# Earlier prefetch of the second half's first gate and up weight tiles on the sync DMA queue, inside the first down-projection loop

A Trainium2 kernel in raw Bass for eight cores, reviewed for correctness before it was run.

## The reference

~~~python
import numpy as np
import jax
import jax.numpy as jnp
def _softmax(x, axis=-1):
    return jax.nn.softmax(x, axis=axis)
def _gelu(x):
    return jax.nn.gelu(x, approximate=True)
def _silu(x):
    return jax.nn.silu(x)
def _sigmoid(x):
    return jax.nn.sigmoid(x)
def _layernorm(x, axis=-1, eps=1e-5):
    m = jnp.mean(x, axis=axis, keepdims=True)
    v = jnp.var(x, axis=axis, keepdims=True)
    return (x - m) / jnp.sqrt(v + eps)
def _scatter_add(tgt, idx, src, axis=0):
    return tgt.at[idx].add(src)
def _segment_sum(src, seg, n):
    return jax.ops.segment_sum(src, seg, n)
kernel_name = 'mk_prb_d1_jaxref_2048_a9c745'
def setup_inputs(seed: int = 0):
    np.random.seed(seed)
    _w = jnp.asarray
    def _L0_attn_setup():
        import jax, jax.numpy as jnp
        import numpy as np
        N_EMBD = 2048
        N_HEAD = 16
        N_KV_HEAD = 4
        HEAD_DIM = N_EMBD // N_HEAD
        N_REP = N_HEAD // N_KV_HEAD
        ROPE_BASE = 1000000.0
        B, T = (2, 2048)
        def _rotate_half(x):
            x1, x2 = jnp.split(x, 2, axis=-1)
            return jnp.concatenate([-x2, x1], axis=-1)
        def _rope(q, k, t):
            pos = jnp.arange(t, dtype=jnp.float32)
            inv_freq = 1.0 / ROPE_BASE ** (jnp.arange(0, HEAD_DIM, 2, dtype=jnp.float32) / HEAD_DIM)
            ang = pos[:, None] * inv_freq[None, :]
            cos = jnp.concatenate([jnp.cos(ang), jnp.cos(ang)], -1)
            sin = jnp.concatenate([jnp.sin(ang), jnp.sin(ang)], -1)
            cos = cos[None, :, None, :]
            sin = sin[None, :, None, :]
            q = q * cos + _rotate_half(q) * sin
            k = k * cos + _rotate_half(k) * sin
            return (q, k)
        key = jax.random.key(seed)
        ks = jax.random.split(key, 9)
        std = 0.02
        proj_std = 0.02 / np.sqrt(2 * 24)
        return {'x': jax.random.normal(ks[0], (B, T, N_EMBD), dtype=jnp.float32), 'Wq': jax.random.normal(ks[1], (N_EMBD, N_HEAD * HEAD_DIM), dtype=jnp.float32) * std, 'bq': jnp.zeros((N_HEAD * HEAD_DIM,), dtype=jnp.float32), 'Wk': jax.random.normal(ks[2], (N_EMBD, N_KV_HEAD * HEAD_DIM), dtype=jnp.float32) * std, 'bk': jnp.zeros((N_KV_HEAD * HEAD_DIM,), dtype=jnp.float32), 'Wv': jax.random.normal(ks[3], (N_EMBD, N_KV_HEAD * HEAD_DIM), dtype=jnp.float32) * std, 'bv': jnp.zeros((N_KV_HEAD * HEAD_DIM,), dtype=jnp.float32), 'Wo': jax.random.normal(ks[4], (N_EMBD, N_EMBD), dtype=jnp.float32) * proj_std, 'bo': jnp.zeros((N_EMBD,), dtype=jnp.float32)}
    _L0_attn_in = _L0_attn_setup()
    def _L0_ffn_setup():
        import jax, jax.numpy as jnp
        import numpy as np
        DIM = 2048
        HID = 5632
        ZERO_POINT = 128.0
        def _qlinear(x, wq, scale):
            W = (wq.astype(jnp.float32) - ZERO_POINT) * scale[:, None]
            return jnp.einsum('bsd,hd->bsh', x, W)
        key = jax.random.key(seed)
        ks = jax.random.split(key, 7)
        B, S = (4, 2048)
        sg = jax.random.uniform(ks[1], (HID,)) * (0.02 / np.sqrt(DIM)) + 0.0001
        su = jax.random.uniform(ks[3], (HID,)) * (0.02 / np.sqrt(DIM)) + 0.0001
        sd = jax.random.uniform(ks[5], (DIM,)) * (0.02 / np.sqrt(HID)) + 0.0001
        return {'x': jax.random.normal(ks[0], (B, S, DIM), dtype=jnp.float32), 'wq_gate': jax.random.randint(ks[2], (HID, DIM), 0, 256, dtype=jnp.int32), 's_gate': sg, 'wq_up': jax.random.randint(ks[4], (HID, DIM), 0, 256, dtype=jnp.int32), 's_up': su, 'wq_down': jax.random.randint(ks[6], (DIM, HID), 0, 256, dtype=jnp.int32), 's_down': sd}
    _L0_ffn_in = _L0_ffn_setup()
    _d = {
        "L0_attn_x": _L0_attn_in["x"],
        "L0_attn_Wq": _L0_attn_in["Wq"],
        "L0_attn_bq": _L0_attn_in["bq"],
        "L0_attn_Wk": _L0_attn_in["Wk"],
        "L0_attn_bk": _L0_attn_in["bk"],
        "L0_attn_Wv": _L0_attn_in["Wv"],
        "L0_attn_bv": _L0_attn_in["bv"],
        "L0_attn_Wo": _L0_attn_in["Wo"],
        "L0_attn_bo": _L0_attn_in["bo"],
        "L0_ffn_wq_gate": _L0_ffn_in["wq_gate"],
        "L0_ffn_s_gate": _L0_ffn_in["s_gate"],
        "L0_ffn_wq_up": _L0_ffn_in["wq_up"],
        "L0_ffn_s_up": _L0_ffn_in["s_up"],
        "L0_ffn_wq_down": _L0_ffn_in["wq_down"],
        "L0_ffn_s_down": _L0_ffn_in["s_down"],
    }
    _x0 = _d["L0_attn_x"]
    _d["L0_attn_x"] = jax.random.normal(jax.random.fold_in(jax.random.key(seed), 1), (2, 8192, 2048), dtype=_x0.dtype)
    del _x0
    return _d
def reference(L0_attn_x, L0_attn_Wq, L0_attn_bq, L0_attn_Wk, L0_attn_bk, L0_attn_Wv, L0_attn_bv, L0_attn_Wo, L0_attn_bo, L0_ffn_wq_gate, L0_ffn_s_gate, L0_ffn_wq_up, L0_ffn_s_up, L0_ffn_wq_down, L0_ffn_s_down):
    def _L0_attn_ref(x, Wq, bq, Wk, bk, Wv, bv, Wo, bo):
        import jax, jax.numpy as jnp
        import numpy as np
        N_EMBD = 2048
        N_HEAD = 16
        N_KV_HEAD = 4
        HEAD_DIM = N_EMBD // N_HEAD
        N_REP = N_HEAD // N_KV_HEAD
        ROPE_BASE = 1000000.0
        B, T = (2, 2048)
        def _rotate_half(x):
            x1, x2 = jnp.split(x, 2, axis=-1)
            return jnp.concatenate([-x2, x1], axis=-1)
        def _rope(q, k, t):
            pos = jnp.arange(t, dtype=jnp.float32)
            inv_freq = 1.0 / ROPE_BASE ** (jnp.arange(0, HEAD_DIM, 2, dtype=jnp.float32) / HEAD_DIM)
            ang = pos[:, None] * inv_freq[None, :]
            cos = jnp.concatenate([jnp.cos(ang), jnp.cos(ang)], -1)
            sin = jnp.concatenate([jnp.sin(ang), jnp.sin(ang)], -1)
            cos = cos[None, :, None, :]
            sin = sin[None, :, None, :]
            q = q * cos + _rotate_half(q) * sin
            k = k * cos + _rotate_half(k) * sin
            return (q, k)
        b, t, _ = x.shape
        q = (x @ Wq + bq).reshape(b, t, N_HEAD, HEAD_DIM)
        k = (x @ Wk + bk).reshape(b, t, N_KV_HEAD, HEAD_DIM)
        v = (x @ Wv + bv).reshape(b, t, N_KV_HEAD, HEAD_DIM)
        q, k = _rope(q, k, t)
        k = jnp.broadcast_to(k[:, :, :, None, :], (b, t, N_KV_HEAD, N_REP, HEAD_DIM)).reshape(b, t, N_HEAD, HEAD_DIM)
        v = jnp.broadcast_to(v[:, :, :, None, :], (b, t, N_KV_HEAD, N_REP, HEAD_DIM)).reshape(b, t, N_HEAD, HEAD_DIM)
        qh = q.transpose(0, 2, 1, 3)
        kh = k.transpose(0, 2, 1, 3)
        vh = v.transpose(0, 2, 1, 3)
        causal = jnp.tril(jnp.ones((t, t), dtype=bool))[None, None]
        bias = jnp.where(causal, 0.0, -1000000000.0).astype(jnp.float32)
        scores = jnp.einsum('bhtd,bhTd->bhtT', qh, kh) / jnp.sqrt(jnp.float32(HEAD_DIM))
        attn_w = jax.nn.softmax(scores + bias, axis=-1)
        attn_out = jnp.einsum('bhtT,bhTd->bhtd', attn_w, vh)
        attn = attn_out.transpose(0, 2, 1, 3).reshape(b, t, N_EMBD)
        return attn @ Wo + bo
    def _L0_ffn_ref(x, wq_gate, s_gate, wq_up, s_up, wq_down, s_down):
        import jax, jax.numpy as jnp
        import numpy as np
        DIM = 2048
        HID = 5632
        ZERO_POINT = 128.0
        def _qlinear(x, wq, scale):
            W = (wq.astype(jnp.float32) - ZERO_POINT) * scale[:, None]
            return jnp.einsum('bsd,hd->bsh', x, W)
        gate = _qlinear(x, wq_gate, s_gate)
        gate = jax.nn.silu(gate)
        up = _qlinear(x, wq_up, s_up)
        return _qlinear(gate * up, wq_down, s_down)
    x = L0_attn_x
    xn = _layernorm(x, axis=-1)
    x = x + _L0_attn_ref(xn, L0_attn_Wq, L0_attn_bq, L0_attn_Wk, L0_attn_bk, L0_attn_Wv, L0_attn_bv, L0_attn_Wo, L0_attn_bo) + _L0_ffn_ref(xn, L0_ffn_wq_gate, L0_ffn_s_gate, L0_ffn_wq_up, L0_ffn_s_up, L0_ffn_wq_down, L0_ffn_s_down)
    return x
~~~

## The kernel before

This version deadlocked:

~~~text
DeadlockException: Deadlock detected!
simulate(): machine quiescent with 5 timeline(s) still parked — deadlock:
  core 0 I-12907: parked on SemWait { wait: SyncWait { sync_type: semaphore, id: 181, ant_name: Some("g_mm"), wait_mode: sem_ge_imm, wait_value: Some(89), wait_reg: None }, receive_overhead_ns: 4 }
  core 0 I-1420: parked on SemWait { wait: SyncWait { sync_type: semaphore, id: 186, ant_name: Some("d_evicted"), wait_mode: sem_ge_imm, wait_value: Some(17), wait_reg: None }, receive_overhead_ns: 0 }
  core 0 I-3348: parked on SemWait { wait: SyncWait { sync_type: semaphore, id: 186, ant_name: Some("d_evicted"), wait_mode: sem_ge_imm, wait_value: Some(17), wait_reg: None }, receive_overhead_ns: 8 }
  core 0 I-36738: parked on SemWait { wait: SyncWait { sync_type: semaphore, id: 180, ant_name: Some("d_cast"), wait_mode: sem_ge_imm, wait_value: Some(11), wait_reg: None }, receive_overhead_ns: 12 }
  core 0 I-7250: parked on SemWait { wait: SyncWait { sync_type: semaphore, id: 170, ant_name: Some("g_ld0"), wait_mode: sem_ge_imm, wait_value: Some(368), wait_reg: None }, receive_overhead_ns: 11 }
  Core 0: DVE waits for SP, SP waits for DVE.
  Core 0: DVE is stuck at I-7250 (EventSemaphore, just before kernel.py:647): g_ld0 (Sem170) is 352 and must be >= 368. SP I-1463 (DMACopy, kernel.py:520) would add 16, but comes 43 instructions after I-1420, where SP is stuck; 21 more instructions would add to it.
[cut]
~~~

Parts that the change does not touch are left out, as marked.

~~~python
import collections
import contextlib
import math
import numpy as np
import concourse.bass as bass
import concourse.mybir as mybir
from concourse.bass_utils import run_bass_kernel_spmd
F32 = mybir.dt.float32
BF16 = mybir.dt.bfloat16
U8 = mybir.dt.uint8
AF = mybir.ActivationFunctionType
ALU = mybir.AluOpType
AX = mybir.AxisListType
T = 8192
D = 2048
OWN = 2048
NCH = 16
NHT = 44
NSLOT = 5
EXPS = 1.0 / math.sqrt(128.0)
LN_EPS = 1e-5
UNITS = [(s, h) for s in range(4) for h in range(16)]
PAIRS = [(u, p) for u, (s, _) in enumerate(UNITS) for p in range(8 * (s + 1))]
PAIR_NO = {up: i for i, up in enumerate(PAIRS)}
RING = [(s, g, j) for s in range(4) for g in range(4) for j in range(s + 1)]
RING_NO = {c: n for n, c in enumerate(RING)}
JOB_MM = {"T": 8, "K": 16, "V": 16, "KN": 4, "CK": 1, "Q": 16, "QN": 4, "CQ": 1, "AT": 4, "WO": 16}
JOB_COST = {"T": 2.5, "K": 16, "V": 16, "KN": 4, "CK": 1, "Q": 16, "QN": 4, "CQ": 1, "AT": 1.2, "WO": 16}
# ... lines 29 to 148 left out
SEQ = schedule()
JOB_NO = {}
JOB_BANK = {}
BANK_JOBS = ([], [])
# ... lines 153 to 171 left out
SEQ_END = {it[1]: x for x, it in enumerate(SEQ) if it[0] == "J" and it[3] == JOB_MM[it[1][0]]}
SEQ_AV = {it[1]: x for x, it in enumerate(SEQ) if it[0] == "AV"}
WO_LIST = [j for j in JOB_NO if j[0] == "WO"]
WO_NO = {j: n for n, j in enumerate(WO_LIST)}
ROPE_LIST = [j for j in sorted(SEQ_END, key=SEQ_END.get) if j[0] in ("K", "Q")]
ROPE_NO = {j: n for n, j in enumerate(ROPE_LIST)}
WOW_NO = {(o, 0): o for o in range(16)}
# ... lines 179 to 190 left out
RING_AT = ring_trigger()
def build_program():
    nc = bass.Bass("TRN2", target_bir_lowering=False)
    x_in = nc.dram_tensor("x_perm", [T, D], F32, kind="ExternalInput").ap()
    x_own = nc.dram_tensor("x_ownT", [16, 128, OWN], F32, kind="ExternalInput").ap()
    wq = nc.dram_tensor("wq_t", [128, 16, 2048], F32, kind="ExternalInput").ap()
    wk = nc.dram_tensor("wk_t", [128, 8192], F32, kind="ExternalInput").ap()
    wv = nc.dram_tensor("wv_t", [128, 8192], F32, kind="ExternalInput").ap()
    wo = nc.dram_tensor("wo_t", [128, 16, 2048], F32, kind="ExternalInput").ap()
    bq_t = nc.dram_tensor("bq_t", [128, 16], F32, kind="ExternalInput").ap()
    bk_t = nc.dram_tensor("bk_t", [128, 4], F32, kind="ExternalInput").ap()
    bv_t = nc.dram_tensor("bv_t", [128, 4], F32, kind="ExternalInput").ap()
    bo_t = nc.dram_tensor("bo_t", [128, 16], F32, kind="ExternalInput").ap()
    wg_d = nc.dram_tensor("wg8", [128, 44, 2048], U8, kind="ExternalInput").ap()
    wu_d = nc.dram_tensor("wu8", [128, 44, 2048], U8, kind="ExternalInput").ap()
    wd_d = nc.dram_tensor("wd8", [128, 16, 44 * 128], U8, kind="ExternalInput").ap()
    sg_t = nc.dram_tensor("sg_t", [128, 44], F32, kind="ExternalInput").ap()
    su_t = nc.dram_tensor("su_t", [128, 44], F32, kind="ExternalInput").ap()
    sd_t = nc.dram_tensor("sd_t", [128, 16], F32, kind="ExternalInput").ap()
    ktab_in = nc.dram_tensor("ktab", [16, 128, 1024], F32, kind="ExternalInput").ap()
    qtab_in = nc.dram_tensor("qtab", [4, 128, 1024], F32, kind="ExternalInput").ap()
    mask_in = nc.dram_tensor("mask", [128, 128], F32, kind="ExternalInput").ap()
    ident_in = nc.dram_tensor("ident", [128, 128], F32, kind="ExternalInput").ap()
    out = nc.dram_tensor("out", [16, 128, OWN], F32, kind="ExternalOutput").ap()
    kt_scr = nc.dram_tensor("kt_scr", [4, 128, T], BF16, kind="Internal").ap()
    v_scr = nc.dram_tensor("v_scr", [128, 64, 4, 129], BF16, kind="Internal").ap()
    xo_scr = nc.dram_tensor("xo_scr", [16, 128, OWN], BF16, kind="Internal").ap()
    ft_scr = nc.dram_tensor("ft_scr", [16, 128, OWN], BF16, kind="Internal").ap()
    acc_scr = nc.dram_tensor("acc_scr", [16, 128, OWN], F32, kind="Internal").ap()
# ... lines 220 to 255 left out
    QT = R3 + NSLOT * (4096 + 4128)
# ... lines 257 to 293 left out
    xt = [at(f"xt{i}", R1 + 81920 + 2048 * i, [128, 512], F32) for i in range(3)]
    gu = at("gu", R1, [128, NHT, 1024], BF16)
    xnf = at("xnf", R2, [128, 16, 1024], BF16)
    FW = [QT, R3]
    wg8 = [at(f"wg8_{i}", FW[i], [128, 2048], U8) for i in range(2)]
    wu8 = [at(f"wu8_{i}", FW[i] + 2048, [128, 2048], U8) for i in range(2)]
    wgb = [at(f"wgb{i}", FW[i] + 4096, [128, 2048], BF16) for i in range(2)]
    wub = [at(f"wub{i}", FW[i] + 8192, [128, 2048], BF16) for i in range(2)]
# ... lines 302 to 307 left out
    P = nc.alloc_psum_tensor("P", [128, 4096], F32).ap()
    BK = [P[:, 512 * i: 512 * (i + 1)] for i in range(8)]
    BKH = [b.bitcast(BF16) for b in BK]
    SB = [P[:, 1024 * i: 1024 * (i + 1)].rearrange("p (t c) -> p t c", t=2) for i in range(2)]
    AVQ = P[:, 2048:2048 + 684].rearrange("p (a c) -> p a c", a=4)
    with contextlib.ExitStack() as stack:
        def sem(name):
            return stack.enter_context(nc.semaphore(name))
        s_id = sem("ident_ld")
        s_const = sem("const_ld")
        s_prep = sem("const_ready")
        s_vones = sem("v_ones")
        s_wk_ld = [sem(f"wk_ld{i}") for i in range(4)]
        s_wv_ld = [sem(f"wv_ld{i}") for i in range(4)]
        s_x_ld = [sem(f"x_ld{i}") for i in range(2)]
        s_xe_ld = [sem(f"xe_ld{i}") for i in range(4)]
        s_ktab = sem("ktab_ld")
        s_qtab = sem("qtab_ld")
        s_wq_ld = [sem(f"wq_ld{i}") for i in range(2)]
        s_ring = [sem(f"ring_ld{i}") for i in range(NSLOT)]
        s_var = sem("variance")
        s_lnv = sem("ln_variance")
        s_rstd = sem("rstd")
        s_xn = sem("xn")
        s_seq = sem("vector_order")
        s_bgmm = [sem(f"bg_mm{i}") for i in range(2)]
        s_bgev = [sem(f"bg_free{i}") for i in range(2)]
        s_rope = sem("roped")
        s_ksq = sem("k_squares")
        s_qsq = sem("q_squares")
        s_dgk = sem("k_max_diag")
        s_dgq = sem("q_max_diag")
        s_csq = sem("c_squared")
        s_cln = sem("c_log")
        s_crt = sem("c_root")
        s_cc = sem("c_ready")
        s_own = sem("own_copied")
        s_kst = [sem(f"k_st{i}") for i in range(2)]
        s_vst = [sem(f"v_st{i}") for i in range(2)]
        s_xost = sem("own_st")
        s_s = sem("scores")
        s_p = sem("p_ready")
        s_m = sem("p_masked")
        s_av = sem("av_pair")
        s_att = sem("att_ready")
        s_fst = [sem(f"feat_st{i}") for i in range(2)]
        s_feat = [sem(f"feat_ld{i}") for i in range(3)]
        s_wo_ld = [sem(f"wo_ld{i}") for i in range(2)]
        s_xt = [sem(f"xt_ld{i}") for i in range(3)]
        s_ost = [sem(f"acc_st{i}") for i in range(3)]
        s_xnf = sem("xnf_ld")
        s_g_ld = [sem(f"g_ld{i}") for i in range(2)]
        s_u_ld = [sem(f"u_ld{i}") for i in range(2)]
        s_d_ld = [sem(f"d_ld{i}") for i in range(2)]
        s_acc = [sem(f"acc_ld{i}") for i in range(2)]
        s_gc = sem("g_cast")
        s_uc = sem("u_cast")
        s_dc = sem("d_cast")
        s_g = sem("g_mm")
        s_u = sem("u_mm")
        s_gs = sem("g_silu")
        s_gu = sem("gu")
        s_dm = sem("d_mm")
        s_dev = sem("d_evicted")
        s_out = [sem(f"out_st{i}") for i in range(2)]
        def bank_of(job):
            return 6 + JOB_BANK[job][0]
        def job_done(e, job):
            b, k = JOB_BANK[job]
            e.wait_ge(s_bgmm[b], k + 1)
        def roped(e, *job):
            e.wait_ge(s_rope, ROPE_NO[job] + 1)
        def job_evicted(e, *jobs):
            for b in range(2):
                n = max([JOB_BANK[j][1] + 1 for j in jobs if JOB_BANK[j][0] == b], default=0)
                if n:
                    e.wait_ge(s_bgev[b], n)
        def x_loaded(e, j):
            if 2 <= j < 6:
                e.wait_ge(s_xe_ld[j - 2], 16)
            else:
                e.wait_ge(s_x_ld[j % 2], 16 if j < 2 else 16 * ((j - 6) // 2 + 2))
        def kv_stored(e, g, r):
            e.wait_ge(s_kst[g % 2], 16 * (2 * r + g // 2 + 1))
            e.wait_ge(s_vst[0], 32 * (r + 1))
            e.wait_ge(s_vst[1], 32 * (r + 1))
        def on_scalar(job):
            return (job[0] == "V" and job[1] < 4) or (job[0] == "T" and job[1] < 16 and job[2] == 1)
        LAST_JOBS = sorted(JOB_NO, key=JOB_NO.get)[-2:]
        NPAIR = len(PAIRS)
        EARLY = PAIR_NO[(59, 31)]
        def sync_program(e):
            e.dma_start(out=xb[0][:], in_=x_in[0:128, :]).then_inc(s_x_ld[0], 16)
            e.dma_start(out=ident_f[:], in_=ident_in[:, :]).then_inc(s_id, 16)
            for j in range(1, 6):
                e.dma_start(out=xbuf[j][:], in_=x_in[128 * j:128 * (j + 1), :]).then_inc(
                    s_x_ld[1] if j == 1 else s_xe_ld[j - 2], 16)
            e.dma_start(out=mask_f[:], in_=mask_in[:, :]).then_inc(s_const, 16)
            e.dma_start(out=bqs[:], in_=bq_t[:, :]).then_inc(s_const, 16)
            e.dma_start(out=bks[:], in_=bk_t[:, :]).then_inc(s_const, 16)
            e.dma_start(out=id4[:], in_=ident_in[0:4, 0:4]).then_inc(s_const, 16)
            e.dma_start(out=ktab[:], in_=ktab_in[0]).then_inc(s_ktab, 16)
            for j in range(6, 8):
                e.wait_ge(s_xn, j - 5)
                e.dma_start(out=xb[j % 2][:], in_=x_in[128 * j:128 * (j + 1), :]
                            ).then_inc(s_x_ld[j % 2], 16)
            e.dma_start(out=bvs[:], in_=bv_t[:, :]).then_inc(s_const, 16)
            e.dma_start(out=sgs[:], in_=sg_t[:, :]).then_inc(s_const, 16)
            e.dma_start(out=sus[:], in_=su_t[:, :]).then_inc(s_const, 16)
            e.dma_start(out=sds[:], in_=sd_t[:, :]).then_inc(s_const, 16)
            e.dma_start(out=bos[:], in_=bo_t[:, :]).then_inc(s_const, 16)
            e.dma_start(out=qtab[:], in_=qtab_in[0]).then_inc(s_qtab, 16)
            for x, it in enumerate(SEQ):
                if it[0] == "J":
                    job, m0, m1 = it[1:]
                    kind, a, b = job
                    if m1 == JOB_MM["T"] and kind == "T" and b == 0 and 8 <= a + 3 < 64:
                        e.wait_ge(s_xn, a + 2)
                        e.dma_start(out=xb[(a + 1) % 2][:],
                                    in_=x_in[(a + 3) * 128:(a + 4) * 128, :]
                                    ).then_inc(s_x_ld[(a + 1) % 2], 16)
                    if m0 == 0 and kind == "WO":
                        w = WO_NO[job]
                        if w >= 3:
                            job_evicted(e, WO_LIST[w - 3])
                        elif w == 2:
                            roped(e, "Q", 3, 15)
                        else:
                            roped(e, "K", 15, 3)
                        e.dma_start(out=xt[w % 3][:], in_=x_own[a][:, b * 512:(b + 1) * 512]
                                    ).then_inc(s_xt[w % 3], 16)
                    if m1 == JOB_MM[kind]:
                        if kind == "K":
                            n = 4 * a + b
                            roped(e, "K", a, b)
                            e.dma_start(out=kt_scr[b][:, a * 512:(a + 1) * 512],
                                        in_=ktst[n % 2][:]).then_inc(s_kst[n % 2], 16)
                            if b == 3 and a + 1 < NCH:
                                e.dma_start(out=ktab[:], in_=ktab_in[a + 1]).then_inc(s_ktab, 16)
                        elif kind == "V":
                            job_evicted(e, job)
                            e.dma_start(out=v_scr[:, 4 * a + b], in_=vst[b % 2][:, :, :]
                                        ).then_inc(s_vst[b % 2], 16)
                        elif kind == "KN" and a % 4 == 3:
                            s = a // 4
                            roped(e, "K", a, 3)
                            e.wait_ge(s_own, a + 1)
                            e.dma_start(out=xo_pv[:, :, s * 512:(s + 1) * 512],
                                        in_=xoT[:, :, :]).then_inc(s_xost, 16)
                            if s == 3:
                                for i in range(2):
                                    e.wait_ge(s_fst[0], 128 * (i + 1))
                                    e.wait_ge(s_fst[1], 128 * (i + 1))
                                    e.dma_start(out=feat[i][:, :, :],
                                                in_=ft_pv[:, :, i * 512:(i + 1) * 512]
                                                ).then_inc(s_feat[i], 16)
                        elif kind == "Q" and b == 15:
                            if a < 3:
                                roped(e, "Q", a, 15)
                                e.dma_start(out=qtab[:], in_=qtab_in[a + 1]).then_inc(s_qtab, 16)
                            else:
                                job_done(e, job)
                                e.wait_ge(s_xost, 64)
                                e.dma_start(out=xnf[:, :, :], in_=xo_pv[:, :, 0:1024]
                                            ).then_inc(s_xnf, 16)
                        elif kind == "AT" and a < 48:
                            job_evicted(e, job)
                            s, h = UNITS[a]
                            e.dma_start(out=ft_scr[h][:, s * 512:(s + 1) * 512],
                                        in_=fstg[a % 2][:]).then_inc(s_fst[a % 2], 16)
                            if a == 47:
                                e.wait_ge(s_fst[0], 384)
                                e.wait_ge(s_fst[1], 384)
                                job_done(e, ("K", 15, 3))
                                e.dma_start(out=feat[2][:, :, :], in_=ft_pv[:, :, 1024:1536]
                                            ).then_inc(s_feat[2], 16)
                        elif kind == "WO":
                            w = WO_NO[job]
                            job_evicted(e, job)
                            e.dma_start(out=acc_scr[a][:, b * 512:(b + 1) * 512],
                                        in_=ost[w % 3][:]).then_inc(s_ost[w % 3], 16)
                if it == ("AV", EARLY):
                    e.wait_ge(s_s, EARLY + 1)
                    e.dma_start(out=wg8[0][:], in_=wg_d[:, 0]).then_inc(s_g_ld[0], 16)
                    e.dma_start(out=wu8[0][:], in_=wu_d[:, 0]).then_inc(s_u_ld[0], 16)
                elif it[0] == "F":
                    e.wait_ge(s_av, NPAIR)
                    e.dma_start(out=wg8[1][:], in_=wg_d[:, 1]).then_inc(s_g_ld[1], 16)
                    e.dma_start(out=wu8[1][:], in_=wu_d[:, 1]).then_inc(s_u_ld[1], 16)
                for n in RING_AT.get(x, ()):
                    s, g, j = RING[n]
                    if n >= NSLOT:
                        e.wait_ge(s_av, ring_last_pair(n - NSLOT) + 1)
                    else:
                        e.wait_ge(s_prep, 2)
                    kv_stored(e, g, 4 * j + 3)
                    e.dma_start(out=kring[n % NSLOT][:],
                                in_=kt_scr[g][:, j * 2048:(j + 1) * 2048]
                                ).then_inc(s_ring[n % NSLOT], 16)
                    e.dma_start(out=vring[n % NSLOT][:, :, :],
                                in_=v_scr[:, 16 * j:16 * j + 16, g, :]
                                ).then_inc(s_ring[n % NSLOT], 16)
            for F in range(2):
                if F:
                    e.wait_ge(s_u, 88)
                    e.dma_start(out=xnf[:, :, :], in_=xo_pv[:, :, 1024:2048]
                                ).then_inc(s_xnf, 16)
                for ht in range(NHT):
                    n, pp = F * NHT + ht, ht % 2
                    if n < 2:
                        continue
                    e.wait_ge(s_gc, n - 1)
                    e.dma_start(out=wg8[pp][:], in_=wg_d[:, ht]).then_inc(s_g_ld[pp], 16)
                    e.wait_ge(s_uc, n - 1)
                    e.dma_start(out=wu8[pp][:], in_=wu_d[:, ht]).then_inc(s_u_ld[pp], 16)
                for m in range(16 * F, 16 * F + 16):
                    o = m % 16
                    if m >= 2:
                        e.wait_ge(s_dc, m - 1)
                    e.dma_start(out=wd8[m % 2][:], in_=wd_d[:, o]).then_inc(s_d_ld[m % 2], 16)
                    if m == 0:
                        for i in range(3):
                            e.wait_ge(s_ost[i], 16 * len(WO_LIST[i::3]))
                    for tc in range(2):
                        if m:
                            e.wait_ge(s_dev, 2 * m - 1 + tc)
                        c0 = F * 1024 + tc * 512
                        e.dma_start(out=acc[tc][:], in_=acc_scr[o][:, c0:c0 + 512]
                                    ).then_inc(s_acc[tc], 16)
            e.wait_ge(s_out[0], 512)
            e.wait_ge(s_out[1], 512)
        def gpsimd_program(e):
            for i in range(4):
                e.dma_start(out=wvb[:, 2048 * i:2048 * (i + 1)],
                            in_=wv[:, 2048 * i:2048 * (i + 1)]).then_inc(s_wv_ld[i], 16)
            for i in range(4):
                e.dma_start(out=wkb[:, 2048 * i:2048 * (i + 1)],
                            in_=wk[:, 2048 * i:2048 * (i + 1)]).then_inc(s_wk_ld[i], 16)
            e.dma_start(out=wqb[0][:], in_=wq[:, 0]).then_inc(s_wq_ld[0], 16)
            e.dma_start(out=wqb[1][:], in_=wq[:, 1]).then_inc(s_wq_ld[1], 16)
            for i in range(2):
                e.memset(vst[i][:, :, 128:129], 1.0).then_inc(s_vones, 1)
            masked = 0
            for x, it in enumerate(SEQ):
                if it[0] == "S":
                    i = it[1]
                    u, p = PAIRS[i]
                    s, h = UNITS[u]
                    em = 2 * p - 16 * s
                    if em >= 0:
                        e.wait_ge(s_p, i + 1)
                        if em % 4 == 2:
                            e.memset(ptb[i % 4][:, :, 128 * (em // 4):32 * em], 0.0)
                        if masked == 0:
                            e.wait_ge(s_prep, 2)
                        masked += 1
                        e.tensor_tensor(out=ptb[i % 4][:, :, 32 * em:32 * em + 64],
                                        in0=ptb[i % 4][:, :, 32 * em:32 * em + 64],
                                        in1=maskb[:, :, :], op=ALU.mult).then_inc(s_m, 1)
                elif it[0] == "J" and it[3] == JOB_MM[it[1][0]]:
                    kind, a, b = it[1]
                    if kind == "V" and b == 3:
                        job_evicted(e, *[("T", 4 * a + t, hf) for t in range(4) for hf in range(2)])
                        if a % 4 == 0 and a:
                            job_done(e, ("Q", a // 4 - 1, 15))
                            e.wait_ge(s_xost, 16 * (a // 4))
                        e.tensor_copy(
                            out=xoT[:, :, (a % 4) * 128:(a % 4 + 1) * 128].rearrange(
                                "p a (t c) -> p a t c", t=4),
                            in_=xnT[a % 2].rearrange("p a (t c) -> p a t c", t=4)[:, :, :, 0:32]
                        ).then_inc(s_own, 1)
                    elif kind == "Q":
                        q = 16 * a + b
                        if q + 2 < 64:
                            job_done(e, it[1])
                            e.dma_start(out=wqb[q % 2][:], in_=wq[:, (q + 2) % 16]
                                        ).then_inc(s_wq_ld[q % 2], 16)
                        if q == 48:
                            e.wait_ge(s_xn, 64)
                            e.dma_start(out=wob[0][:], in_=wo[:, 0]).then_inc(s_wo_ld[0], 16)
                            e.dma_start(out=wob[1][:], in_=wo[:, 1]).then_inc(s_wo_ld[1], 16)
                    elif kind == "CQ":
                        e.wait_ge(s_crt, 4 * a + b + 1)
                        if a:
                            e.wait_ge(s_p, PAIR_NO[(16 * (a - 1) + 4 * b + 3, 8 * a - 1)] + 1)
                        e.tensor_scalar(out=ccol[:, 4 * b:4 * b + 4], in0=croot[:], scalar1=-1.0,
                                        scalar2=None, op0=ALU.mult).then_inc(s_cc, 1)
                    elif kind == "WO" and b >= 2:
                        k = WOW_NO[(a, b - 2)]
                        if k + 2 < 32:
                            job_done(e, it[1])
                            e.dma_start(out=wob[k % 2][:], in_=wo[:, (k + 2) % 16]
                                        ).then_inc(s_wo_ld[k % 2], 16)
            for m in range(32):
                F, o = m // 16, m % 16
                for tc in range(2):
                    c0 = F * 1024 + tc * 512
                    e.wait_ge(s_dev, 2 * m + tc + 1)
                    e.dma_start(out=out[o][:, c0:c0 + 512], in_=dst[tc][:]
                                ).then_inc(s_out[tc], 16)
            e.wait_ge(s_out[0], 512)
            e.wait_ge(s_out[1], 512)
        def vector_program(e):
            count = [0]
            def mark(ins):
                count[0] += 1
                ins.then_inc(s_seq, 1)
            def settle(e):
                e.wait_ge(s_seq, count[0])
            e.memset(eps_c[:], LN_EPS)
            e.memset(cb_c[:], math.log(EXPS))
            e.memset(ones4[:], 1.0)
            e.memset(mkrun[:], 0.0)
            mark(e.memset(onehot[:, :, :], 0.0))
            settle(e)
            for i in range(4):
                e.memset(onehot[:, i, i:i + 1], 1.0)
            def ln_stats(j):
                i = j % 2
                x_loaded(e, j)
                for k in range(4):
                    st = e.bn_stats(out=stats[i][:, k, :], in_=xbuf[j][:, 512 * k:512 * (k + 1)])
                mark(st)
                settle(e)
                e.bn_aggr(out=mv[i][:], in_=stats[i].rearrange("p a c -> p (a c)")
                          ).then_inc(s_var, 1)
            def ln_norm(j):
                i = j % 2
                e.wait_ge(s_rstd, j + 1)
                if j >= 2:
                    job_done(e, ("T", j - 2, 1))
                e.tensor_scalar(out=xnb[i][:], in0=xbuf[j][:], scalar1=mv[i][:, 0:1],
                                scalar2=rstd[i][:], op0=ALU.subtract,
                                op1=ALU.mult).then_inc(s_xn, 1)
            def cast_gate_up(n):
                pp = n % 2
                e.wait_ge(s_g_ld[pp], 16 * (n // 2 + 1))
                if n >= 2:
                    e.wait_ge(s_u, 2 * (n - 1))
                e.tensor_scalar(out=wgb[pp][:], in0=wg8[pp][:], scalar1=-128.0, scalar2=None,
                                op0=ALU.add).then_inc(s_gc, 1)
                e.wait_ge(s_u_ld[pp], 16 * (n // 2 + 1))
                e.tensor_scalar(out=wub[pp][:], in0=wu8[pp][:], scalar1=-128.0, scalar2=None,
                                op0=ALU.add).then_inc(s_uc, 1)
            def cast_down(m):
                e.wait_ge(s_d_ld[m % 2], 16 * (m // 2 + 1))
                if m >= 2:
                    e.wait_ge(s_dm, 2 * (m - 1))
                e.tensor_scalar(out=wdb[m % 2][:], in0=wd8[m % 2][:], scalar1=-128.0,
                                scalar2=None, op0=ALU.add).then_inc(s_dc, 1)
            ln_stats(0)
            e.wait_ge(s_id, 16)
            e.tensor_copy(out=ident_bf[:], in_=ident_f[:]).then_inc(s_prep, 1)
            ln_norm(0)
            ln_stats(1)
            rope_left = []
            def rope_end():
                if not rope_left:
                    return
                kind, a, b = job = rope_left.pop()
                src = kb[ROPE_NO[job] % 2]
                tab = ktab if kind == "K" else qtab
                if b == 0:
                    if kind == "K":
                        e.wait_ge(s_ktab, 16 * (a + 1))
                    else:
                        e.wait_ge(s_qtab, 16 * (a + 1))
                job_evicted(e, job)
                e.tensor_tensor(out=rb[0:64, :], in0=src[64:128, :], in1=tab[64:128, 512:1024],
                                op=ALU.mult)
                mark(e.tensor_tensor(out=rb[64:128, :], in0=src[0:64, :], in1=tab[0:64, 512:1024],
                                     op=ALU.mult))
                mark(e.tensor_tensor(out=t1[:], in0=src[:], in1=tab[:, 0:512], op=ALU.mult))
                if kind == "K":
                    n = 4 * a + b
                    if n >= 2:
                        e.wait_ge(s_kst[n % 2], 16 * (n // 2))
                    dest = ktst[n % 2][:]
                else:
                    job_done(e, job)
                    dest = qt[:, b * 512:(b + 1) * 512]
                settle(e)
                e.tensor_tensor(out=dest, in0=t1[:], in1=rb[:], op=ALU.add
                                ).then_inc(s_rope, 1)
                if kind == "K":
                    if a and b == 0:
                        job_done(e, ("QN", a // 4 - 1, 3) if a % 4 == 0 else ("KN", a - 1, 0))
                elif b == 0:
                    job_done(e, ("KN", 4 * a + 3, 0))
                elif b % 4 == 0:
                    job_done(e, ("QN", a, b // 4 - 1))
                roped(e, kind, a, b)
                e.tensor_tensor(out=sqb[b % 4][:], in0=dest, in1=dest, op=ALU.mult
                                ).then_inc(s_ksq if kind == "K" else s_qsq, 1)
            for x, it in enumerate(SEQ):
                if it[0] == "AV":
                    i = it[1]
                    u, p = PAIRS[i]
                    s, h = UNITS[u]
                    if p < 8 * (s + 1) - 1:
                        continue
                    e.wait_ge(s_av, i + 1)
                    mark(e.reciprocal(out=rinv[:], in_=AVQ[:, :, 128]))
                    settle(e)
                    if u >= 2:
                        job_done(e, ("AT", u - 2, 0))
                    e.tensor_tensor(out=attb[u % 2].rearrange("p (a c) -> p a c", a=4),
                                    in0=AVQ[:, :, 0:128],
                                    in1=rinv.unsqueeze(2).broadcast_to([128, 4, 128]),
                                    op=ALU.mult).then_inc(s_att, 1)
                    rope_end()
                    if i == PAIR_NO[(60, 31)]:
                        cast_gate_up(0)
                    continue
                if (it[0] == "S" and PAIRS[it[1]][1] == 0) or (
                        it[0] == "J" and it[2] == 0 and it[1][0] in ("KN", "QN")):
                    rope_end()
                if it[0] != "J" or it[3] != JOB_MM[it[1][0]]:
                    continue
                job = it[1]
                kind, a, b = job
# ... lines 729 to 818 left out
            for F in range(2):
                for ht in range(NHT):
                    n = F * NHT + ht
                    if n == 0:
                        pass
                    elif ht + 1 < NHT:
                        cast_gate_up(n + 1)
                    else:
# ... lines 827 to 838 left out
                for m in range(16 * F, 16 * F + 16):
                    if m < 16 * F + 15:
                        cast_down(m + 1)
                    if m == 8:
                        cast_gate_up(NHT)
                    for tc in range(2):
                        e.wait_ge(s_acc[tc], 16 * (m + 1))
# ... lines 846 to 851 left out
        def scalar_program(e):
# ... lines 853 to 860 left out
            for x, it in enumerate(SEQ):
# ... lines 862 to 885 left out
                elif it[0] == "J" and it[3] == JOB_MM[it[1][0]]:
# ... lines 887 to 909 left out
                    elif kind == "V" and on_scalar(job):
# ... lines 911 to 916 left out
                        e.activation(out=vst[b % 2][:, :, 0:128],
                                     in_=BK[bank].rearrange("p (g c) -> p g c", g=4),
                                     func=AF.Identity).then_inc(free, 1)
            for n in range(2 * NHT):
                ht = n % NHT
                for tc in range(2):
                    e.wait_ge(s_g, 2 * n + tc + 1)
# ... lines 924 to 927 left out
        def tensor_program(e):
            def gate_up(F, ht):
                n, pp = F * NHT + ht, ht % 2
                b0 = 4 * pp
                e.wait_ge(s_gc, n + 1)
# ... lines 933 to 1078 left out
            for F in range(2):
                if F:
                    e.wait_ge(s_xnf, 16 * (F + 1))
                for ht in range(NHT):
                    if F or ht:
                        gate_up(F, ht)
                for m in range(16 * F, 16 * F + 16):
                    o = m % 16
                    e.wait_ge(s_dc, m + 1)
                    if o >= 4:
                        e.wait_ge(s_dev, 2 * (m - 3))
                    for ht in range(NHT):
                        if o == 0 and (ht == 0 or ht > 40):
                            e.wait_ge(s_gu, 88 * F + 2 * max(ht + 1, 41))
                        for tc in range(2):
                            dmm = e.matmul(out=BK[2 * (o % 4) + tc],
                                           lhsT=wdb[m % 2][:, ht * 128:(ht + 1) * 128],
                                           rhs=gu[:, ht, tc * 512:(tc + 1) * 512],
                                           start=(ht == 0), stop=(ht == NHT - 1))
                            if ht == NHT - 1:
                                dmm.then_inc(s_dm, 1)
        blk = stack.enter_context(nc.Block())
# ... lines 1101 to 1106 left out
_ROPE_BASE = 1000000.0
# ... lines 1108 to 1113 left out
def host_inmaps(L0_attn_x, L0_attn_Wq, L0_attn_bq, L0_attn_Wk, L0_attn_bk,
# ... lines 1115 to 1153 left out
    for cid in range(8):
# ... lines 1155 to 1164 left out
        in_maps.append(dict(
            x_perm=np.ascontiguousarray(x[b][perm]),
            x_ownT=np.ascontiguousarray(x[b, c::4].T).reshape(16, 128, OWN),
            wq_t=wqH, wk_t=wkH, wv_t=wvH, wo_t=woH, bq_t=bq_t, bk_t=bk_t, bv_t=bv_t, bo_t=bo_t,
            wg8=wgH, wu8=wuH, wd8=wdH, sg_t=sg_t, su_t=su_t, sd_t=sd_t,
            ktab=ktab, qtab=qtab, mask=mask, ident=ident,
        ))
# ... lines 1172 to 1185 left out
~~~

## The change

The feed-forward part runs in two token halves, each a gate/up loop of 44 tiles followed by a down loop of 16 tiles. The vector engine casts the second half's first gate and up tiles (number 44) in the middle of the first down loop, at `m == 8`, so that the tensor engine can start the second half without delay. The change makes the sync queue issue the loads of those tiles at `m == 6` of the same loop and skips them at their old place at the head of the second gate/up loop. The bytes are then in SBUF before the cast asks for them.

~~~diff
--- before.py
+++ after.py
@@ -513,9 +513,9 @@
                     e.dma_start(out=xnf[:, :, :], in_=xo_pv[:, :, 1024:2048]
                                 ).then_inc(s_xnf, 16)
                 for ht in range(NHT):
                     n, pp = F * NHT + ht, ht % 2
-                    if n < 2:
+                    if n < 2 or n == NHT:
                         continue
                     e.wait_ge(s_gc, n - 1)
                     e.dma_start(out=wg8[pp][:], in_=wg_d[:, ht]).then_inc(s_g_ld[pp], 16)
                     e.wait_ge(s_uc, n - 1)
@@ -524,8 +524,11 @@
                     o = m % 16
                     if m >= 2:
                         e.wait_ge(s_dc, m - 1)
                     e.dma_start(out=wd8[m % 2][:], in_=wd_d[:, o]).then_inc(s_d_ld[m % 2], 16)
+                    if m == 6:
+                        e.dma_start(out=wg8[0][:], in_=wg_d[:, 0]).then_inc(s_g_ld[0], 16)
+                        e.dma_start(out=wu8[0][:], in_=wu_d[:, 0]).then_inc(s_u_ld[0], 16)
                     if m == 0:
                         for i in range(3):
                             e.wait_ge(s_ost[i], 16 * len(WO_LIST[i::3]))
                     for tc in range(2):
~~~

## The check

The check is the build for the chip, then a run in the instruction-level simulator with its race detector on. The run must end, and the outputs must be finite and agree with the reference within bounds. The ways it can end:

A. it passes
B. a data race: two accesses to the same memory (SBUF, PSUM or DRAM) that nothing orders, a PSUM bank conflict among them
C. a semaphore race: a wait that different increments can meet, or an increment or clear that is not ordered with a wait and can change what the wait sees
D. deadlock or hang: instructions wait on each other for ever, whether the build finds the cycle, the simulator stops, or the run times out
E. NaN or inf turns up in an output or on the way
F. wrong values: finite, but they differ from the reference by more than the check allows
G. a read of memory that was never written or still holds another tile's data, or an access out of bounds
H. the build refuses the kernel: no space, an operand or instruction that the hardware rules do not allow, or a check of the builder such as low-precision accumulation
I. the chip stops the program with an error

## The review, before the run

**The old cycle.** At `m == 8` DVE runs `cast_gate_up(NHT)`, which waits for `s_g_ld[0]` >= 16*(44//2+1) = 368. That load stood after SP's whole F=0 down loop. SP was parked at m=9, tc=0 on `s_dev` >= 17, which is the eviction of m=8, and DVE does that only after the cast.

**Does SP now reach the load?**
- SP at m=6 needs `s_dc` >= 5, so `cast_down(4)`, which DVE issues in its m=3 trip.
- Its earlier acc waits reach `s_dev` >= 10 (m=4 evicted). None depends on m=8.
- DVE at m=8 first runs `cast_down(9)`, which needs `s_d_ld[1]` >= 80, the fifth odd load. SP issues it at m=9 after `s_dev` >= 16 and `s_dc` >= 8, and both are met by then.
- The cast then finds its loads issued, DVE evicts m=8, and `s_dev` 17 releases SP, GpSimd and, through `s_dc`, PE.

**Counts.** Even n from 0 to 44 gives 23 loads, or 368, on both `s_g_ld[0]` and `s_u_ld[0]`. `n == NHT` skips exactly one trip, so nothing is loaded twice. Later waits `16*(n//2+1)` still match. `m == 6` and `m == 8` each occur only in F=0. Tile 44 has ht=0 and parity 0, so `wg8[0]` and `wg_d[:, 0]` are right, as are the up pair.

**WAR on `wg8[0]` and `wu8[0]`.** The new DMAs drop `wait_ge(s_gc, 43)` and the matching `s_uc` wait. The last reader is cast 42 on DVE.
- `cast_down(0)` comes after cast 43 in DVE order, and SP has waited for `s_dc` >= 5.
- A semaphore path backs this up: cast 42 feeds PE through `s_gc`, PE's later down matmuls raise `s_dm`, and `cast_down(2)` waits on that.
- The n=42 load landed before cast 42, so WAW and the older semaphore waits are ordered too. No earlier wait on `s_g_ld[0]` can be met by the new increment.

**WAR on `wgb[0]` and `wub[0]`.** Cast 44 waits for `s_u` >= 86, so tile 42's up matmuls are done. Loads 45 and 46 wait for `s_gc` and `s_uc` >= 44 and 45, so casts 43 and 44 are done before their source buffers are refilled.

**SBUF overlap.** The new DMA runs while the down buffers are live, and their addresses are not shown. `wd8[0]`, `wd8[1]` and `acc` are already loaded while casts 42 and 43 may be outstanding, so the design must keep them clear of the gate staging. `qt`, which shares `FW[0]`, is long dead.

**PSUM at the half boundary.** This deserves the least trust, since most of `gate_up` is hidden and cast 44 now proves eviction only through m=7.
- Tile 44 writes from bank 4*pp = 0, and banks 0–3 last held m=12 and m=13.
- PE waits for `s_xnf` >= 32. SP issues that load after the m=15 acc waits, `s_dev` >= 29 and 30, so m=14 is evicted.
- Tile 45 uses banks 4–7 and needs `s_gc` >= 46. Cast 45 comes after every F=0 eviction in DVE order.
- Both are ordered even without an explicit `s_dev` wait.
- Entering down at o=0, `s_dc` follows the gu product of ht=42, so banks 0 and 1 are free in both halves.

**Rest of F=1.**
- `xnf` is overwritten only after `s_u` >= 88.
- `wd8[0]` at m=16 waits for `s_dc` >= 15.
- o >= 4 waits for `s_dev` >= 2*(m-3).
- Output semaphores reach 32*16 = 512.

**Numerics.** No arithmetic, shape or dtype changes. The second half repeats the first half's code, but it was not reached in the stopped run.

Chances: A 81%, B 5%, C 2%, D 5%, E 1%, F 3%, G 1%, H 1%, I 1%.

Forecast: A

## The result

The version passed the check. It also gave the right result on a Trainium2 chip.

## Why

**The circular wait is gone.** The stopped run gives both ends of it.
- On DVE, trip m=8 of the first down loop runs `cast_gate_up(NHT)` ahead of that trip's `for tc in range(2)` evictions. The cast waits for `s_g_ld[0]` >= 16*(44//2+1) = 368, and the report shows 352.
- In the old SP code, m=9's wait `e.wait_ge(s_dev, 2 * m - 1 + tc)`, which is 17, stood before the n=44 load at the head of the F=1 loop. The report puts that load 43 instructions after SP's stuck wait.
- So DVE waited for a load behind SP's wait, and SP waited for the m=8 eviction behind DVE's cast.

In the new code the load stands at m=6, behind `s_dc` >= 5 and the m=5 acc waits, the last of which is `s_dev` >= 10. Both are met by DVE work before trip m=8. The passing run confirms that the program ends.

**The place has a window.** These bounds come from counting and were not run.
- At m=10 or later the load would again stand behind m=9's wait for 17, and the same deadlock would return. At m=9 it would still come before that wait.
- At m=0 or m=1 SP has no `s_dc` wait yet. Its last cast waits, at n=43, are `s_gc` and `s_uc` >= 42, which prove only casts 0 to 41. Cast 42 could still be reading `wg8[0]` or `wu8[0]`, which would be a race.

**The dropped waits are covered.** The old n=44 trip waited for `s_gc` and `s_uc` >= 43, so for cast 42.
- At m=6 SP has passed `s_dc` >= 5, the end of `cast_down(4)`. DVE issues that in trip m=3, after the whole F=0 gate/up loop.
- For the gate tile a cross-engine chain says the same (a PE wait on `s_uc` for the up tile is not printed). PE's `gate_up` has `e.wait_ge(s_gc, n + 1)`. Its down matmuls follow and raise `s_dm`, and `cast_down(4)` waits for `s_dm` >= 6.

The race detector reported nothing.

**The counts stay exact.** Even tiles 0 to 44 make 23 loads, or 368. `n == NHT` removes the old load. Had it stayed, tile 44 would have been loaded twice, and `s_g_ld[0]` would have stood at 384 before tile 46 arrived. Cast 46 waits for exactly 384 and could have started on stale bytes (not run).

**The cast's destination is free.** Cast 44 writes `wgb[0]` and `wub[0]` after `s_u` >= 86, which is both up matmul groups of tiles 0 to 42.

**PSUM at the half boundary.** Tile 44 starts at bank 0. The last down results in banks 0–3 are m=12 and m=13. PE first waits for `s_xnf` >= 32, and SP issues that load after `s_dev` >= 30, so m=0 to 14 are evicted. The passing run covered this boundary, which the stopped run did not reach, since it ended at m=8.

**Not settled.** The rest of `gate_up`, the DVE lines at the end of each gate/up loop and several SBUF addresses are not printed. The pass shows that they hold together, but not which line does the ordering. No time was reported, so nothing shows whether the earlier load makes the kernel faster.

## On a chip

The simulator pass alone leaves open how the DMA engines' real timing and completion order play out; the DMA page of the Trainium skill says that only the full semaphore count proves that data has landed. The code waits for the full 368 before cast 44, and the reported chip run gave the right result. That settles the runs made, not every timing.

## The review in hindsight

The forecast was right. The deciding step was placing both sides in code order: "The cast then finds its loads issued, DVE evicts m=8". It followed from checking that the m=6 load and the m=9 `wd8[1]` load each stand before SP's wait for 17.

The second useful step was asking what replaced the removed `s_gc` and `s_uc` waits, and answering with a semaphore chain rather than queue order alone.

One real flaw is tone. "`cast_down(0)` comes after cast 43 in DVE order" and "`s_dc` follows the gu product of ht=42" are stated flatly, though the lines that would show them are not printed. The first was not needed: `cast_down(4)`, in a printed loop, already carries the argument. The second should have been marked as an inference; the printed `s_gu` wait at o=0, ht=0 covers only tiles 0 to 40.

## What to carry to other kernels

When a load moves to another place in a queue, find both limits of the move: it must come before any wait that depends on its consumer, and after something that proves the old bytes were read. Waits that disappear with the old place need a named replacement, counted with numbers. Check too that the old issue is removed exactly once, because an extra increment on a reused load semaphore lets a later wait pass early.
